# A change to a kernel

A Trainium2 kernel in Tile. Each change is traced through the code before it is run; then its result is given, and at the end why.

## The inputs

From the reference program:

~~~python
kernel_name = 'mk_adj_seq_d4_adj_256_b119c5'
~~~

The reference program's inputs, by name, type and shape:

~~~text
x: float32 [3327, 256]
adj: int32 [3327, 3327]
L0_gnn_Wt: float32 [64, 256]
L0_gnn_bt: float32 [64]
L0_gnn_Wa: float32 [1, 64]
L0_gnn_ba: float32 [1]
L0_gnn_Wp: float32 [256, 64]
L0_gnn_bp: float32 [256]
L0_gnn_gamma: float32 [256]
L0_gnn_beta: float32 [256]
L1_gnn_w_qkv: float32 [256, 768]
L1_gnn_w_proj: float32 [256, 256]
L1_gnn_b_proj: float32 [256]
L1_gnn_w1: float32 [256, 1024]
L1_gnn_b1: float32 [1024]
L1_gnn_w2: float32 [1024, 256]
L1_gnn_b2: float32 [256]
L1_gnn_g1: float32 [256]
L1_gnn_be1: float32 [256]
L1_gnn_g2: float32 [256]
L1_gnn_be2: float32 [256]
L2_gnn_w_qkv: float32 [256, 768]
L2_gnn_w_proj: float32 [256, 256]
L2_gnn_b_proj: float32 [256]
L2_gnn_w1: float32 [256, 1024]
L2_gnn_b1: float32 [1024]
L2_gnn_w2: float32 [1024, 256]
L2_gnn_b2: float32 [256]
L2_gnn_g1: float32 [256]
L2_gnn_be1: float32 [256]
L2_gnn_g2: float32 [256]
L2_gnn_be2: float32 [256]
L3_gnn_w_qkv: float32 [256, 768]
L3_gnn_w_proj: float32 [256, 256]
L3_gnn_b_proj: float32 [256]
L3_gnn_w1: float32 [256, 1024]
L3_gnn_b1: float32 [1024]
L3_gnn_w2: float32 [1024, 256]
L3_gnn_b2: float32 [256]
L3_gnn_g1: float32 [256]
L3_gnn_be1: float32 [256]
L3_gnn_g2: float32 [256]
L3_gnn_be2: float32 [256]
~~~

## The kernel

This version passes the check below. Parts that the changes do not touch are left out, as marked.

~~~python
from contextlib import ExitStack
import concourse.bass as bass
import concourse.tile as tile
from concourse import mybir
from concourse.masks import make_identity
from concourse._compat import with_exitstack
FP = mybir.dt.float32
BF = mybir.dt.bfloat16
I32 = mybir.dt.int32
U32 = mybir.dt.uint32
AF = mybir.ActivationFunctionType
ALU = mybir.AluOpType
AX = mybir.AxisListType
PSUM = bass.MemoryType.PSUM
DRAM = bass.MemoryType.DRAM
P = 128
N = 3327
D = 256
HEADS = 8
HD = D // HEADS
FF = 1024
H0 = 64
LAYERS = (1, 2, 3)
EPS = 1e-5
NEG0 = -9000000000000000.0
NEG = -1e30
SCALE = HD ** -0.5
NB = (N + P - 1) // P
NP = NB * P
LAST = N - (NB - 1) * P
ROWS = [P] * (NB - 1) + [LAST]
GROUPS = [list(range(g, min(g + 4, NB))) for g in range(0, NB, 4)]
FIN = [list(range(a, z)) for a, z in ((0, 4), (4, 8), (8, 12), (12, 16), (16, 20), (20, 23), (23, 25), (25, 26))]
CAPS = [34, 23, 22, 21, 20, 19, 19, 18, 18, 17, 17, 17, 16, 16, 15, 15, 15, 14, 14, 13, 13, 12, 12, 11, 10, 9]
LW = 40
BINS = 64
SEGS = 13
SEGW = 256
CAND = SEGS * 8
NODE = 2 * D + CAND + 1
KVW = 2 * D + 1
SLW = 2 * D + 16
SG = 4
SLOTS = 12
AHEAD = 3
NODES = 4
EARLY = 3
FH = FF // P // 2
ORDER = list(range(NB - 2, -1, -1)) + [NB - 1]
CHUNKS = [ORDER[k:k + 2][::-1] for k in range(0, NB - 2, 2)] + [[0], [NB - 1]]
@with_exitstack
def kernel_body(ctx: ExitStack, tc: tile.TileContext, ins, out: bass.AP):
    nc = tc.nc
    def wt(L, name):
        return ins[f"L{L}_gnn_{name}"]
    const = ctx.enter_context(tc.tile_pool(name="const", bufs=1))
    dram = ctx.enter_context(tc.tile_pool(name="dram", bufs=1, space=DRAM))
    small = ctx.enter_context(tc.tile_pool(name="small", bufs=4))
    ident = const.tile([P, P], FP, name="ident")
    make_identity(nc, ident)
    ident_bf = const.tile([P, P], BF, name="ident_bf")
    nc.vector.tensor_copy(ident_bf, ident)
    ones = const.tile([P, P], FP, name="ones")
    nc.vector.memset(ones, 1.0)
    zeros_bf = const.tile([1, 2 * P], BF, name="zeros_bf")
    nc.vector.memset(zeros_bf, 0.0)
    mhalf = const.tile([P, 4], FP, name="mhalf")
    nc.vector.memset(mhalf, -0.5)
    kv_dr = {L: dram.tile([NP, KVW if L == 1 else 2 * D], FP, name=f"kv{L}") for L in LAYERS}
    node_dr = dram.tile([NP, NODE], FP, name="node")
    cand_dr = dram.tile([NP, CAND + 1], FP, name="cand")
    q_dr = {L: dram.tile([P, NB, D], FP, name=f"q{L}") for L in LAYERS[1:]}
    perm = const.tile([P, NB], U32, name="perm")
    pv = const.tile([P, 3, 16], FP, name="pv")
    pf = const.tile([P, NB], FP, name="permf")
    lists = ctx.enter_context(tc.tile_pool(name="lists", bufs=1))
    idx = lists.tile([P, NB, LW], U32, name="idx")
    bias = lists.tile([P, NB, LW], FP, name="bias")
    found = lists.tile([P, NB, 2], FP, name="found")
    segb = lists.tile([P, SEGS, 8], FP, name="segb")
    for s in range(SEGS):
        nc.gpsimd.memset(segb[:, s, :], float(s * SEGW))
    wq_pool = ctx.enter_context(tc.tile_pool(name="wq", bufs=1))
    def load_wq(L):
        t = wq_pool.tile([P, 2, 3 * D], FP, tag="wq", name=f"wq{L}")
        nc.scalar.dma_start(t, wt(L, "w_qkv").rearrange("(c p) n -> p c n", p=P))
        return t
    brow = const.tile([6, D], FP, name="brow")
    b3 = const.tile([6, 3, D], BF, name="b3")
    bsum = const.tile([3, 6, D], BF, name="bsum")
    ones3 = const.tile([3, P], BF, name="ones3")
    nc.vector.memset(ones3, 1.0)
    def bias_rows():
        for k in range(3):
            nc.vector.tensor_copy(b3[:, k, :], brow)
            if k < 2:
                nc.vector.tensor_sub(brow, brow, b3[:, k, :])
        for k in range(3):
            nc.sync.dma_start(bsum[k:k + 1, :, :], b3[:, k, :])
    def variances(views, name):
        n = len(views)
        mv = small.tile([P, 4, 2], FP, tag="mv", name=f"mv_{name}")
        for j, v in enumerate(views):
            st = small.tile([P, 6], FP, tag="st", name=f"st_{name}_{j}")
            nc.vector.bn_stats(st, v)
            nc.vector.bn_aggr(mv[:, j, :], st)
        r = small.tile([P, 4], FP, tag="rsig", name=f"rsig_{name}")
        nc.vector.tensor_scalar(r[:, :n], mv[:, :n, 1], EPS, None, ALU.add)
        return mv, r
    def powers(r, n):
        nc.gpsimd.tensor_tensor(r[:, :n], r[:, :n], mhalf[:, :n], ALU.pow)
    def moments(views, name):
        mv, r = variances(views, name)
        powers(r, len(views))
        return mv, r
    def normed(pool, views, mv, rs, name):
        n = len(views)
        nm = small.tile([P, 4], FP, tag="nmu", name=f"nmu_{name}")
        nc.vector.scalar_tensor_tensor(nm[:, :n], mv[:, :n, 0], -1.0, rs[:, :n], ALU.mult, ALU.mult)
        xns = []
        for j, v in enumerate(views):
            xn = pool.tile([P, D], FP, tag="xn", name=f"xn_{name}_{j}")
            nc.scalar.activation(xn, v, AF.Identity, bias=nm[:, j:j + 1], scale=rs[:, j:j + 1])
            xns.append(xn)
        return xns
    def turned(psum, dst, xns, gain, shift, name):
        pb = psum(f"pn_{name}").rearrange("p (c r) -> p c r", c=2)
        w = len(xns) * P
        for j, xn in enumerate(xns):
            for c in range(2):
                nc.tensor.transpose(pb[:, c, j * P:(j + 1) * P], xn[:, c * P:(c + 1) * P], ident)
        for c in range(2):
            nc.scalar.activation(dst[:, c, :w], pb[:, c, :w], AF.Identity,
                                 bias=shift[:, c:c + 1], scale=gain[:, c:c + 1])
    def norm_T(pool, psum, dst, views, gain, shift, name):
        mv, rs = moments(views, name)
        for j0 in range(0, len(views), 2):
            js = slice(j0, min(j0 + 2, len(views)))
            xns = normed(pool, views[js], mv[:, js, :], rs[:, js], f"{name}_{j0}")
            turned(psum, dst[:, :, j0 * P:], xns, gain, shift, f"{name}_{j0}")
    def gains(L, k):
        return pv[:, L - 1, 4 * k:4 * k + 2], pv[:, L - 1, 4 * k + 2:4 * k + 4]
    def qkv_rows(pool, psum, wq, hT, L, name):
        pk = psum(f"pk_{name}")
        for c in range(2):
            nc.tensor.matmul(pk, hT[:, c, :], wq[:, c, D:], start=(c == 0), stop=(c == 1))
        kv = pool.tile([P, 2 * D], FP, tag="kv", name=f"kvr_{name}")
        nc.scalar.copy(kv, pk)
        pq = psum(f"pq_{name}")
        for c in range(2):
            nc.tensor.matmul(pq[:, :D], hT[:, c, :], wq[:, c, :D], start=(c == 0), stop=(c == 1))
        q = pool.tile([P, D], FP, tag="qr", name=f"qr_{name}")
        nc.scalar.copy(q, pq[:, :D])
        return kv, q
    nodes_ = {}
    def node_rows(b):
        if b not in nodes_:
            nodes_[b] = lists.tile([P, NODE], FP, tag="node", bufs=NODES, name=f"node_{b}")
        nc.gpsimd.indirect_dma_start(
            out=nodes_[b], out_offset=None, in_=node_dr[:, :],
            in_offset=bass.IndirectOffsetOnAxis(ap=perm[:, b:b + 1], axis=0))
    def node_cand(b):
        nodes_[b] = lists.tile([P, NODE], FP, tag="node", bufs=NODES, name=f"node_{b}")
        nc.gpsimd.indirect_dma_start(
            out=nodes_[b][:, 2 * D:], out_offset=None, in_=cand_dr[:, :],
            in_offset=bass.IndirectOffsetOnAxis(ap=perm[:, b:b + 1], axis=0))
    def node_list(b):
# ... lines 168 to 171 left out
        cg = lists.tile([P, CAND], FP, tag="cg", bufs=2, name=f"cg_{b}")
        nc.vector.scalar_tensor_tensor(cg, cd, 0.0, segb.rearrange("p s k -> p (s k)"), ALU.is_gt, ALU.mult)
        nc.vector.tensor_add(cg, cg, cd)
        ls = lists.tile([P, LW], FP, tag="ls", bufs=2, name=f"ls_{b}")
        for k in range(nr):
            nc.vector.max(out=ls[:, 8 * k:8 * k + 8], in_=cg)
            if k < nr - 1:
                nc.vector.match_replace(out=cg, in_to_replace=ls[:, 8 * k:8 * k + 8], in_values=cg, imm_value=0.0)
        em = lists.tile([P, LW], FP, tag="em", bufs=2, name=f"em_{b}")
        own = lists.tile([P, 1], FP, tag="own", bufs=1, name=f"own_{b}")
# ... lines 182 to 188 left out
    with ExitStack() as st:
        l0 = st.enter_context(tc.tile_pool(name="l0", bufs=1))
        l0w = st.enter_context(tc.tile_pool(name="l0w", bufs=2))
        ps_t = st.enter_context(tc.tile_pool(name="ps_t", bufs=2, space=PSUM))
        ps_a = st.enter_context(tc.tile_pool(name="ps_a", bufs=2, space=PSUM))
        ps_g = st.enter_context(tc.tile_pool(name="ps_g", bufs=4, space=PSUM))
        def big(name):
            return ps_g.tile([P, 512], FP, tag="g", name=name)
        x0 = l0.tile([P, NB, D], FP, name="x0")
        wt_raw = l0.tile([H0, D], FP, name="wt_raw")
        nc.scalar.dma_start(wt_raw, ins["L0_gnn_Wt"])
        wp_raw = l0.tile([P, 2, H0], FP, name="wp_raw")
        nc.scalar.dma_start(wp_raw, ins["L0_gnn_Wp"].rearrange("(c p) h -> p c h", p=P))
        nrow = 3 * D + 2 * H0 + 1
        row = l0w.tile([1, nrow], FP, tag="aT", bufs=3, name="row")
        o = 0
        for name, n in (("gamma", D), ("beta", D), ("bp", D), ("bt", H0), ("Wa", H0), ("ba", 1)):
            src = ins[f"L0_gnn_{name}"]
            nc.scalar.dma_start(row[:, o:o + n], src if len(src.shape) == 2 else src[None, :])
            o += n
        nc.vector.memset(x0[96:P, NB - 1, :], 0.0)
        for g, blocks in enumerate(GROUPS):
            full = [i for i in blocks if ROWS[i] == P]
            nc.sync.dma_start(x0[:, full[0]:full[0] + len(full), :],
                              ins["x"][full[0] * P:(full[-1] + 1) * P, :].rearrange("(k p) d -> p k d", p=P))
        for p0, p1 in ((0, 112), (112, LAST)):
            nc.sync.dma_start(x0[p0:p1, NB - 1, :], ins["x"][(NB - 1) * P + p0:(NB - 1) * P + p1, :])
        a32s, abfs = {}, {}
        def load(i):
            a32s[i] = l0w.tile([P, N], I32, tag="a32", bufs=3, name=f"a32_{i}")
            r = ROWS[i]
            for p0, p1 in (((0, P),) if r == P else ((0, 112), (112, r))):
                nc.sync.dma_start(a32s[i][p0:p1], ins["adj"][i * P + p0:i * P + p1, :])
        def cast(i):
            r = ROWS[i]
            abfs[i] = l0w.tile([P, NP], BF, tag="abf", bufs=3, name=f"abf_{i}")
            nc.gpsimd.memset(abfs[i][:, N:], 0.0)
            if r < P:
                nc.gpsimd.memset(abfs[i][96:P, :], 0.0)
            nc.scalar.copy(abfs[i][:r, :N], a32s.pop(i)[:r])
# ... lines 229 to 231 left out
        cols = l0.tile([P, P], FP, name="cols")
# ... lines 233 to 243 left out
        it_i = l0.tile([P, P], I32, name="it_i")
        nc.gpsimd.iota(it_i, pattern=[[1, P]], base=0, channel_multiplier=0)
        it = l0.tile([P, P], FP, name="it")
        nc.vector.tensor_copy(it, it_i)
        pid_i = l0.tile([P, 1], I32, name="pid_i")
        nc.gpsimd.iota(pid_i, pattern=[[0, 1]], base=0, channel_multiplier=1)
        pid = l0.tile([P, 1], FP, name="pid")
        nc.vector.tensor_copy(pid, pid_i)
        tri = l0.tile([P, P], BF, name="tri")
        nc.vector.tensor_scalar(tri, it, pid, None, ALU.is_gt)
        low = l0.tile([BINS, BINS], FP, name="low")
        nc.vector.tensor_scalar(low, it[:BINS, :BINS], pid[:BINS], None, ALU.is_lt)
        ones_bf = l0.tile([P, P], BF, name="ones_bf")
        nc.vector.memset(ones_bf, 1.0)
        num = l0.tile([P, SEGS, SEGW], BF, name="num")
# ... lines 259 to 262 left out
        oh = l0.tile([P, NB, BINS], BF, name="oh")
        r1 = l0.tile([P, NB], FP, name="r1")
        seen = l0.tile([P, BINS], BF, name="seen")
        nc.gpsimd.memset(seen, 0.0)
        wtT = l0.tile([P, 2, H0], FP, name="wtT")
        wpT = l0.tile([H0, D], FP, name="wpT")
# ... lines 269 to 274 left out
        rowb = l0.tile([P, nrow], FP, name="rowb")
# ... lines 276 to 284 left out
        h_sb = l0w.tile([P, NB, H0], FP, tag="aT", bufs=3, name="h_sb")
        rest = l0w.tile([P, NB, H0], FP, tag="aT", bufs=3, name="h_rest")
        hs = l0.tile([P, NB, 3 * H0 + 1], BF, name="hs")
        nc.vector.memset(hs[:, :, 3 * H0:], 1.0)
        PAIRS = [list(range(b, b + 2)) for b in range(0, NB, 2)]
        xTs = {}
        def x_turned(m):
            xTs[m] = l0w.tile([P, 2, 2 * P], FP, tag="hT0", name=f"xT_{m}")
            pb = big(f"px_{m}").rearrange("p (c r) -> p c r", c=2)
            for j, i in enumerate(PAIRS[m]):
                for c in range(2):
                    nc.tensor.transpose(pb[:, c, j * P:(j + 1) * P], x0[:, i, c * P:(c + 1) * P], ident)
            nc.scalar.copy(xTs[m], pb)
        def h_rows(m):
# ... lines 299 to 305 left out
            nc.vector.tensor_add(h_sb[:, bs, :], ph[:, :2 * H0].rearrange("p (b h) -> p b h", b=2),
                                 bt_b[:, None, :].to_broadcast([P, 2, H0]))
            if m % 2 == 0 and m < len(PAIRS) - 1:
                return
            bs = slice(2 * m - 2 * (m % 2), 2 * m + 2)
# ... lines 311 to 314 left out
            nc.vector.tensor_copy(hs[:, bs, 2 * H0:3 * H0], rest[:, bs])
        for m in range(len(PAIRS)):
            x_turned(m)
            h_rows(m)
        allb = [P, NB, H0]
        nc.vector.tensor_mul(rest, h_sb, wa_b[:, None, :].to_broadcast(allb))
        s = l0.tile([P, NB], FP, name="s")
        nc.vector.tensor_reduce(s, rest, AX.X, ALU.add)
        nc.vector.tensor_scalar(s, s, ba_b, None, ALU.add)
        nc.vector.scalar_tensor_tensor(s, s, 0.2, s, ALU.mult, ALU.max)
        ph = big("phsum")
        for i in range(NB):
            r = ROWS[i]
            nc.tensor.matmul(ph[:, :H0], ones[:r, :], h_sb[:r, i, :], start=(i == 0), stop=(i == NB - 1))
        hsum = l0.tile([P, H0], FP, name="hsum")
# ... lines 330 to 332 left out
        def finish(f):
            blocks = FIN[f]
            n = len(blocks)
            b0 = blocks[0]
            acc = accs.pop(f)
            def sv(name):
                t = l0w.tile([P, 4], FP, tag=name, name=f"{name}_{f}")
                return t[:, :n]
            dc = small.tile([P, 4], FP, tag="dc", name=f"dc_{f}")
# ... lines 342 to 363 left out
            hn = l0w.tile([P, 4, H0], FP, tag="hn", name=f"hn_{f}")[:, :n]
# ... lines 365 to 375 left out
            t = l0w.tile([P, 4, BINS], FP, tag="t3", name=f"cnt_{f}")
# ... lines 377 to 385 left out
            t3 = l0w.tile([P, 4, H0], FP, tag="t3", name=f"t3_{f}")[:, :n]
# ... lines 387 to 395 left out
            nT = l0w.tile([H0, 4 * P], FP, tag="nT", bufs=1, name=f"nT_{f}")
# ... lines 397 to 399 left out
            for j0 in range(0, n, 2):
                m = min(2, n - j0)
                ps = big(f"pp_{f}_{j0}").rearrange("p (b d) -> p b d", d=D)
                for j in range(j0, j0 + m):
                    nc.tensor.matmul(ps[:, j - j0, :], nT[:, j * P:(j + 1) * P], wpT, start=True, stop=True)
                pps.append((j0, m, ps))
            yield
            for j0, m, ps in pps:
# ... lines 408 to 414 left out
            nm = small.tile([P, 4], FP, tag="nmu", name=f"nm0_{f}")
# ... lines 416 to 428 left out
            for j0 in range(0, n, 2):
# ... lines 430 to 432 left out
                hT = l0w.tile([P, 2, 2 * P], FP, tag="hT0", name=f"hT0_{f}_{j0}")
                turned(big, hT, xns, *gains(1, 0), f"q1_{f}_{j0}")
                yield
                for j in range(len(xns)):
                    i = b0 + j0 + j
                    kv, q = qkv_rows(l0w, big, wq1, hT[:, :, j * P:(j + 1) * P], 1, f"1_{i}")
# ... lines 439 to 442 left out
        def order():
            pc = big("pc_tot")
            nc.tensor.matmul(pc[:BINS, :P], seen, ones_bf, start=True, stop=True)
            cnt = l0.tile([BINS, P], FP, name="cntc")
            nc.vector.tensor_copy(cnt, pc[:BINS, :P])
            pb = big("pc_base")
            nc.tensor.matmul(pb[:, :BINS], cnt, low, start=True, stop=True)
            base = l0.tile([P, BINS], FP, name="base")
            nc.vector.tensor_copy(base, pb[:, :BINS])
            rest = l0w.tile([P, NB, BINS], FP, tag="aT", bufs=3, name="o_base")
            nc.vector.tensor_mul(rest, oh, base[:, None, :].to_broadcast([P, NB, BINS]))
            rank = l0.tile([P, NB], FP, name="rank")
            nc.vector.tensor_reduce(rank, rest, AX.X, ALU.add)
            nc.vector.tensor_add(rank, rank, r1)
            nc.sync.dma_start(kv_dr[1][:, 2 * D:KVW].rearrange("(k p) o -> p (k o)", p=P), rank)
            yield
            rk_i = l0.tile([P, 2, NB], I32, name="rk_i")
            nc.vector.tensor_copy(rk_i[:, 0, :], rank)
            nc.vector.tensor_scalar(rk_i[:, 1, :], rk_i[:, 0, :], 7, None, ALU.arith_shift_right)
            nc.vector.tensor_scalar(rk_i[:, 0, :], rk_i[:, 0, :], P - 1, None, ALU.bitwise_and)
            rk = l0.tile([P, 2, NB], FP, name="rk")
            nc.vector.tensor_copy(rk, rk_i)
            one_hi = l0.tile([P, NB, NB], BF, name="one_hi")
            nc.vector.tensor_tensor(one_hi, rk[:, 1, :, None].to_broadcast([P, NB, NB]),
                                    it[:, None, :NB].to_broadcast([P, NB, NB]), ALU.is_equal)
            ids = l0.tile([P, NB, 2, NB], BF, name="ids")
            nc.vector.tensor_scalar(ids[:, :, 0, :], one_hi, pid, None, ALU.mult)
            nc.vector.tensor_tensor(ids[:, :, 1, :], one_hi, it[:, :NB, None].to_broadcast([P, NB, NB]), ALU.mult)
            yield
            one_lo = l0w.tile([P, NB, P], BF, tag="aT", bufs=3, name="one_lo")
            pp = big("pp_perm")
            half = NB // 2
            for k0 in range(0, NB, half):
                bs = slice(k0, k0 + half)
                nc.vector.tensor_tensor(one_lo[:, bs], rk[:, 0, bs, None].to_broadcast([P, half, P]),
                                        it[:, None, :].to_broadcast([P, half, P]), ALU.is_equal)
                for k in range(k0, k0 + half):
                    nc.tensor.matmul(pp[:, :2 * NB], one_lo[:, k, :], ids[:, k, :, :].rearrange("p a b -> p (a b)"),
                                     start=(k == 0), stop=(k == NB - 1))
                yield
            lo_sb = l0.tile([P, 2, NB], FP, name="lo_sb")
            nc.vector.tensor_copy(lo_sb, pp[:, :2 * NB].rearrange("p (a b) -> p a b", a=2))
            nc.vector.scalar_tensor_tensor(pf, lo_sb[:, 1, :], float(P), lo_sb[:, 0, :], ALU.mult, ALU.add)
            nc.vector.tensor_copy(perm, pf)
            for b in ORDER[:EARLY]:
                node_cand(b)
            yield
            yield
            for b in ORDER[:EARLY]:
                node_list(b)
                yield
        under = []
        def steps(k):
            for _ in range(k):
                for e in list(under):
                    if next(e, 0) == 0:
                        under.remove(e)
        aTs, cands = {}, {}
        last_of = {b[-1]: f for f, b in enumerate(FIN)}
        first_of = {b[0]: f for f, b in enumerate(FIN)}
        in_fin = {i: (f, j) for f, b in enumerate(FIN) for j, i in enumerate(b)}
        def gains_in():
            pt = big("pt_cols")
            nc.tensor.transpose(pt[:, :P], cols, ident)
            nc.vector.tensor_copy(pv, pt[:, :48].rearrange("p (l k) -> p l k", l=3))
        gains_in()
        bias_rows()
        for i in range(NB):
            if i > 2:
                load(i)
            cast(i)
            abf = abfs.pop(i)
            aT = l0w.tile([P, NB, P], BF, tag="aT", bufs=3, name=f"aT_{i}")
            for k0 in range(0, NB, 8):
                kn = min(8, NB - k0)
                pt = ps_t.tile([P, 8, P], BF, tag="pt", name=f"pt_{i}_{k0}")
                for m in range(kn):
                    nc.tensor.transpose(pt[:, m, :], abf[:, (k0 + m) * P:(k0 + m + 1) * P], ident_bf)
                nc.scalar.activation(aT[:, k0:k0 + kn, :], pt[:, :kn, :], AF.Sign)
            pa = ps_a.tile([P, 512], FP, tag="acc", name=f"pa_{i}")
            for k in range(NB):
                nc.tensor.matmul(pa[:, :3 * H0 + 1], aT[:, k, :], hs[:, k, :],
                                 start=(k == 0), stop=(k == NB - 1))
            cand = l0w.tile([P, CAND + 1], FP, tag="cand", name=f"cand_{i}")
            ab3 = abf.rearrange("p (s c) -> p s c", s=SEGS)
            nc.vector.tensor_mul(ab3, ab3, num)
            for m in range(SEGS):
                nc.vector.max(out=cand[:, 8 * m:8 * m + 8], in_=ab3[:, m, :])
            f, j = in_fin[i]
            if j == 0:
                accs[f] = l0w.tile([P, 4, 3 * H0 + 1], FP, tag="acc", name=f"acc_{f}")
            nc.scalar.copy(accs[f][:, j, :], pa[:, :3 * H0 + 1])
            nc.scalar.copy(cand[:, CAND:], accs[f][:, j, 3 * H0:])
            nc.sync.dma_start(cand_dr[i * P:(i + 1) * P, :], cand)
            nc.sync.dma_start(node_dr[i * P:(i + 1) * P, 2 * D:], cand)
            if i in last_of:
                under.append(finish(last_of[i]))
                if i <= FIN[-3][-1]:
                    while under:
                        steps(1)
                else:
                    next(under[-1])
        under.append(order())
        while under:
            steps(1)
    with ExitStack() as st:
        keep = st.enter_context(tc.tile_pool(name="keep", bufs=1))
        wts = st.enter_context(tc.tile_pool(name="wts", bufs=1))
        work = st.enter_context(tc.tile_pool(name="work", bufs=2))
        slots = st.enter_context(tc.tile_pool(name="slots", bufs=SLOTS))
        ps_g = st.enter_context(tc.tile_pool(name="ps2_g", bufs=4, space=PSUM))
        ps_o = st.enter_context(tc.tile_pool(name="ps2_o", bufs=2, space=PSUM))
        ps_q = st.enter_context(tc.tile_pool(name="ps2_q", bufs=1, space=PSUM))
        def gen(name):
            return ps_g.tile([P, 512], FP, tag="g", name=name)
        x_sb = keep.tile([P, NB, D], FP, name="x_sb")
        qws = [ps_q.tile([P, 512], FP, name=f"qw{k}") for k in range(2)]
        def node_x(b):
            nc.scalar.copy(x_sb[:, b, :], nodes_[b][:, :D])
        def load_weights(L):
            w = {}
            for name, c, n in (("w_proj", 2, D), ("w1", 2, FF), ("w2", 8, D)):
                w[name] = wts.tile([P, c, n], FP, tag=name, name=f"{name}_{L}")
                nc.sync.dma_start(w[name], wt(L, name).rearrange("(c p) n -> p c n", p=P))
            return w
        def tail(L, w, wqn, blocks, oT):
            n = len(blocks)
            b0 = blocks[0]
            tag = f"{L}_{b0}"
            xi = x_sb[:, b0:b0 + n, :]
            views = [x_sb[:, b, :] for b in blocks]
            pp = gen(f"pp_{tag}").rearrange("p (b d) -> p b d", d=D)
            nc.tensor.matmul(pp[:, :n, :], ones3,
                             bsum[:, 2 * L - 2, None, :].to_broadcast([3, n, D]), start=True, stop=False)
            for j in range(n):
                for c in range(2):
                    nc.tensor.matmul(pp[:, j, :], oT[:, c, j * P:(j + 1) * P], w["w_proj"][:, c, :],
                                     start=False, stop=(c == 1 and j == n - 1))
            yield 1
            nc.vector.tensor_add(xi, xi, pp[:, :n, :])
            mv, rs = variances(views, f"f{tag}")
            yield 2
            powers(rs, n)
            yield AHEAD - 1
            xns = normed(work, views, mv, rs, f"f{tag}")
            yield 1
            fT = work.tile([P, 2, 2 * P], FP, tag="fT", name=f"fT_{tag}")
            turned(gen, fT, xns, *gains(L, 1), f"f{tag}")
            yield 1
            pd = None
            while hidden:
                yield 1
            hidden.append(tag)
            for h in range(2):
                gT = work.tile([P, FH, 2 * P], FP, tag="gT", name=f"gT_{tag}_{h}")
                for f0 in range(0, FH, 2):
                    pu = gen(f"pu_{tag}_{h}_{f0}").rearrange("p (a r) -> p a r", a=2)
                    for a in range(2):
                        f = h * FH + f0 + a
                        for c in range(2):
                            nc.tensor.matmul(pu[:, a, :n * P], w["w1"][:, c, f * P:(f + 1) * P],
                                             fT[:, c, :n * P], start=(c == 0), stop=(c == 1))
                    for a in range(2):
                        f = h * FH + f0 + a
                        nc.scalar.activation(gT[:, f0 + a, :n * P], pu[:, a, :n * P], AF.Gelu_apprx_tanh,
                                             bias=pv[:, L - 1, 8 + f:9 + f])
                yield 1
                if h == 0:
                    pd = gen(f"pd_{tag}").rearrange("p (b d) -> p b d", d=D)
                    nc.tensor.matmul(pd[:, :n, :], ones3,
                                     bsum[:, 2 * L - 1, None, :].to_broadcast([3, n, D]), start=True, stop=False)
                for j in range(n):
                    for f in range(FH):
                        nc.tensor.matmul(pd[:, j, :], gT[:, f, j * P:(j + 1) * P], w["w2"][:, h * FH + f, :],
                                         start=False, stop=(h == 1 and f == FH - 1 and j == n - 1))
                if h == 0:
                    yield 1
            hidden.remove(tag)
            yield 1
            nc.vector.tensor_add(xi, xi, pd[:, :n, :])
            if L == LAYERS[-1]:
                yield 2
                for b in blocks:
                    r = ROWS[b]
                    nc.gpsimd.indirect_dma_start(
                        out=out, out_offset=bass.IndirectOffsetOnAxis(ap=perm[:r, b:b + 1], axis=0),
                        in_=x_sb[:r, b, :], in_offset=None)
                return
            mv, rs = variances(views, f"h{tag}")
            yield 2
            powers(rs, n)
            yield AHEAD - 1
            xns = normed(work, views, mv, rs, f"h{tag}")
            yield 1
            hT = work.tile([P, 2, 2 * P], FP, tag="fT", name=f"hT_{tag}")
            turned(gen, hT, xns, *gains(L + 1, 0), f"h{tag}")
            yield 1
            for j, b in enumerate(blocks):
                kv, q = qkv_rows(work, gen, wqn, hT[:, :, j * P:(j + 1) * P], L + 1, f"{L + 1}_{b}")
                nc.sync.dma_start(kv_dr[L + 1][b * P:(b + 1) * P, :], kv)
                nc.sync.dma_start(q_dr[L + 1][:, b, :], q)
                if j < n - 1:
                    yield 1
        def cuts(b):
            n = -(-CAPS[b] // SG)
            at = [CAPS[b] * k // n for k in range(n + 1)]
            return list(zip(at[:-1], at[1:]))
        class Attend:
            def __init__(self, L, b):
                self.L, self.b, self.tag, self.S = L, b, f"{L}_{b}", CAPS[b]
                self.cuts = cuts(b)
                self.tiles = []
                self.vdone = 0
                w = qws[ORDER.index(b) % 2]
                self.qp = w[:, :D]
                self.pw = w[:, 512 - max(D, self.S * HEADS):512].rearrange("p (s h) -> p s h", h=HEADS)
            def load_q(self):
                if self.L == LAYERS[0]:
                    self.q = nodes_[self.b][:, D:2 * D]
                else:
                    self.q = work.tile([P, D], FP, tag="q", bufs=3, name=f"q_{self.tag}")
                    nc.sync.dma_start(self.q, q_dr[self.L][:, self.b, :])
            def place_q(self):
                nc.scalar.copy(self.qp, self.q)
            def gather(self, g):
                a, z = self.cuts[g]
                t = slots.tile([P, SG, SLW], FP, tag="slot", name=f"sl_{self.tag}_{g}")
                w = KVW if self.L == LAYERS[0] else 2 * D
                for k in range(a, z):
                    nc.gpsimd.indirect_dma_start(
                        out=t[:, k - a, :w], out_offset=None, in_=kv_dr[self.L][:, :],
                        in_offset=bass.IndirectOffsetOnAxis(ap=idx[:, self.b, k:k + 1], axis=0))
                self.tiles.append(t)
            def scores(self, g):
                a, z = self.cuts[g]
                n = z - a
                if g == 0:
                    self.sc = work.tile([P, LW, HEADS], FP, tag="sc", name=f"sc_{self.tag}")
                if self.L == LAYERS[0]:
                    nc.scalar.copy(idx[:, self.b, a:z], self.tiles[g][:, :n, 2 * D])
                kq = self.tiles[g][:, :n, :D]
                nc.vector.tensor_mul(kq, kq, self.qp[:, None, :].to_broadcast([P, n, D]))
                nc.vector.tensor_reduce(self.sc[:, a:z, :],
                                        kq.rearrange("p s (h d) -> p s h d", h=HEADS), AX.X, ALU.add)
            def exps(self):
                S = self.S
                scs = self.sc[:, :S, :]
                nc.vector.tensor_add(scs, scs, bias[:, self.b, :S, None].to_broadcast([P, S, HEADS]))
                mx = work.tile([P, HEADS], FP, tag="mx", name=f"mx_{self.tag}")
                nc.vector.tensor_reduce(mx, scs.rearrange("p s h -> p h s"), AX.X, ALU.max)
                nc.vector.tensor_sub(scs, scs, mx[:, None, :].to_broadcast([P, S, HEADS]))
                nc.scalar.activation(scs, scs, AF.Exp, scale=SCALE)
            def shares(self):
                S = self.S
                scs = self.sc[:, :S, :]
                sm = work.tile([P, HEADS], FP, tag="sm", name=f"sm_{self.tag}")
                nc.vector.tensor_reduce(sm, scs.rearrange("p s h -> p h s"), AX.X, ALU.add)
                nc.vector.reciprocal(sm, sm)
                nc.vector.tensor_mul(self.pw[:, :S, :], scs, sm[:, None, :].to_broadcast([P, S, HEADS]))
                self.po = ps_o.tile([P, 2, P], FP, tag="po", name=f"po_{self.tag}")
                nc.tensor.matmul(self.po.rearrange("p c r -> p (c r)"), zeros_bf[:, :P], zeros_bf,
                                 start=True, stop=False)
            def values(self, oT, j):
                g = self.vdone
                a, z = self.cuts[g]
                n = z - a
                t = self.tiles[g]
                vv = t[:, :n, D:2 * D].rearrange("p s (h d) -> p s h d", h=HEADS)
                nc.vector.tensor_mul(vv, vv, self.pw[:, a:z, :, None].to_broadcast([P, n, HEADS, HD]))
                for k in range(n):
                    for c in range(2):
                        nc.tensor.matmul(self.po[:, c, :], t[:, k, D + c * P:D + (c + 1) * P], ident,
                                         is_transpose=True, start=False,
                                         stop=(a + k == self.S - 1 and c == 1))
                self.vdone += 1
                if self.vdone < len(self.cuts):
                    return False
                nc.scalar.copy(oT[:, :, j * P:(j + 1) * P], self.po)
                return True
        place = {b: (m, j) for m, blocks in enumerate(CHUNKS) for j, b in enumerate(blocks)}
        tails = []
        hidden = []
        def turn():
            for e in list(tails):
                e[0] -= 1
                if e[0] <= 0:
                    e[0] = next(e[1], None)
                    if e[0] is None:
                        tails.remove(e)
        def layer(L):
            w = load_weights(L)
            wqn = load_wq(L + 1) if L < LAYERS[-1] else None
            att = [Attend(L, b) for b in ORDER]
            todo = [(a, g) for a in att for g in range(len(a.cuts))]
            turns = len(todo)
            held = 0
            sent = 0
            oTs = {}
            left = [len(c) for c in CHUNKS]
            first = L == LAYERS[0]
            if first:
                for b in ORDER[:EARLY]:
                    node_rows(b)
                    node_x(b)
            att[0].load_q()
            att[0].place_q()
            att[1].load_q()
            att[1].place_q()
            before = None
            def part(a):
                m, j = place[a.b]
                if m not in oTs:
                    oTs[m] = work.tile([P, 2, 2 * P], FP, tag="oT", name=f"oT_{L}_{m}")
                if a.values(oTs[m], j):
                    left[m] -= 1
                    if not left[m]:
                        tails.append([1, tail(L, w, wqn, CHUNKS[m], oTs.pop(m))])
            now = 0
            for k, a in enumerate(att):
                n = len(a.cuts)
                if k + 2 < NB:
                    att[k + 2].load_q()
                for g in range(n):
                    if first and g == 0:
                        if k + EARLY < NB:
                            node_rows(ORDER[k + EARLY])
                        if EARLY <= k + 2 < NB:
                            node_list(ORDER[k + 2])
                            node_x(ORDER[k + 2])
                    while sent < turns and held < SLOTS and sent - now <= AHEAD:
                        todo[sent][0].gather(todo[sent][1])
                        sent += 1
                        held += 1
                    a.scores(g)
                    if g == n - 1:
                        a.exps()
                        if k + 2 < NB:
                            att[k + 2].place_q()
                    turn()
                    if k == NB - 1:
                        turn()
                    if before is not None:
                        if g == 0:
                            before.shares()
                        goal = max(g + 1, -(-len(before.cuts) * (g + 1) // max(n - 1, 1)))
                        while before.vdone < min(goal, len(before.cuts)):
                            part(before)
                            held -= 1
                    now += 1
                before = a
            before.shares()
            while before.vdone < len(before.cuts):
                part(before)
                turn()
            while tails:
                turn()
        with tc.manual_schedule():
            for L in LAYERS:
                layer(L)
        capr = keep.tile([P, 3, NB], FP, name="capr")
        for m, c in enumerate(CAPS):
            nc.gpsimd.memset(capr[:, 0, m:m + 1], float(c))
            nc.gpsimd.memset(capr[:, 2, m:m + 1], float((c + 7) // 8 * 8))
        nc.gpsimd.memset(capr[:, 1, :], 1.0)
        pad = keep.tile([P, 1], FP, name="pad")
        nc.vector.tensor_scalar(pad, pf[:, NB - 1:], float(N), None, ALU.is_lt)
        nc.vector.tensor_copy(capr[:, 1, NB - 1:], pad)
        f1 = keep.tile([P, NB], FP, name="f1")
        f2 = keep.tile([P, NB], FP, name="f2")
        dg_ = found[:, :, 1]
        nc.vector.tensor_sub(f1, capr[:, 2, :], found[:, :, 0])
        nc.vector.tensor_tensor(f1, f1, dg_, ALU.not_equal)
        nc.vector.tensor_tensor(f2, dg_, capr[:, 0, :], ALU.is_gt)
        nc.vector.tensor_add(f1, f1, f2)
        nc.vector.tensor_tensor(f2, dg_, capr[:, 1, :], ALU.is_lt)
        nc.vector.tensor_add(f1, f1, f2)
        fl = keep.tile([P, 2], FP, name="fl")
        nc.vector.tensor_reduce(fl[:, 0:1], f1, AX.X, ALU.add)
        pfl = gen("pfl")
        nc.tensor.matmul(pfl[0:1, 0:1], fl[:, 0:1], ones[:, 0:1], start=True, stop=True)
        flag = const.tile([1, 1], I32, name="flag")
        nc.vector.tensor_scalar(flag, pfl[0:1, 0:1], 0.5, None, ALU.is_gt)
    general(tc, nc, ins, out, node_dr, flag, const, dram, ident, ones3, mhalf, pv, bsum)
def general(tc, nc, ins, out, node_dr, flag, const, dram, ident, ones3, mhalf, pv, bsum):
    fv = nc.values_load(flag[0:1, 0:1], min_val=0, max_val=1)
    adjp = dram.tile([NP, NP], I32, name="adjp")
    xg = dram.tile([NP, D], FP, name="xg")
    kTg = dram.tile([2, P, NP], FP, name="kTg")
    qTg = dram.tile([2, P, NP], FP, name="qTg")
    vg = dram.tile([NP, D], FP, name="vg")
    with tc.If(fv != 0), ExitStack() as st:
        gk = st.enter_context(tc.tile_pool(name="gk", bufs=1))
        gw = st.enter_context(tc.tile_pool(name="gw", bufs=1))
        ps = st.enter_context(tc.tile_pool(name="gps", bufs=2, space=PSUM))
        zero = gk.tile([P, NB], I32, name="zero")
        nc.vector.memset(zero, 0)
        nc.sync.dma_start(adjp[0:N, 0:N], ins["adj"])
        nc.sync.dma_start(adjp[:, N:NP].rearrange("(k p) c -> p (k c)", p=P), zero)
        nc.sync.dma_start(adjp[N:NP, :].rearrange("a (k p) -> p (a k)", p=P), zero)
        nc.sync.dma_start(xg[:, :], node_dr[:, :D])
        def norm(x, gain, shift, dst):
            s6 = gw.tile([P, 6], FP, tag="s6", name="s6")
            mv = gw.tile([P, 2], FP, tag="gmv", name="gmv")
            rs = gw.tile([P, 1], FP, tag="grs", name="grs")
            nc.vector.bn_stats(s6, x)
            nc.vector.bn_aggr(mv, s6)
            nc.gpsimd.tensor_scalar(rs, mv[:, 1:2], EPS, None, ALU.add)
            nc.gpsimd.tensor_tensor(rs, rs, mhalf[:, :1], ALU.pow)
            xn = gw.tile([P, D], FP, tag="gxn", name="gxn")
            nc.vector.tensor_scalar(xn, x, mv[:, 0:1], rs, ALU.subtract, ALU.mult)
            pt = ps.tile([P, 512], FP, tag="a", name="gpt")
            for c in range(2):
                nc.tensor.transpose(pt[:, c * P:(c + 1) * P], xn[:, c * P:(c + 1) * P], ident)
                nc.scalar.activation(dst[:, c, :], pt[:, c * P:(c + 1) * P], AF.Identity,
                                     bias=shift[:, c:c + 1], scale=gain[:, c:c + 1])
        for L in LAYERS:
            wq, wp, w1, w2 = (gk.tile([P, c, n], FP, tag=name, name=f"g{name}{L}") for name, c, n in (
                ("w_qkv", 2, 3 * D), ("w_proj", 2, D), ("w1", 2, FF), ("w2", 8, D)))
            for t, name in ((wq, "w_qkv"), (wp, "w_proj"), (w1, "w1"), (w2, "w2")):
                nc.sync.dma_start(t, ins[f"L{L}_gnn_{name}"].rearrange("(c p) n -> p c n", p=P))
            l = L - 1
            with tc.For_i(0, NP, P) as r0:
                x = gw.tile([P, D], FP, tag="gx", name="gx")
                nc.sync.dma_start(x, xg[bass.ds(r0, P), :])
                hT = gw.tile([P, 2, P], FP, tag="ghT", name="ghT")
                norm(x, pv[:, l, 0:2], pv[:, l, 2:4], hT)
                for which, dst in ((0, qTg), (1, kTg)):
                    for m in range(2):
                        pq = ps.tile([P, 512], FP, tag="b", name="gpq")
                        for c in range(2):
                            o = which * D + m * P
                            nc.tensor.matmul(pq[:, :P], wq[:, c, o:o + P], hT[:, c, :],
                                             start=(c == 0), stop=(c == 1))
                        t = gw.tile([P, P], FP, tag="gt", name="gt")
                        nc.vector.tensor_copy(t, pq[:, :P])
                        nc.sync.dma_start(dst[m, :, bass.ds(r0, P)], t)
                pq = ps.tile([P, 512], FP, tag="b", name="gpv")
                for c in range(2):
                    nc.tensor.matmul(pq[:, :D], hT[:, c, :], wq[:, c, 2 * D:], start=(c == 0), stop=(c == 1))
                t = gw.tile([P, D], FP, tag="gt2", name="gt2")
                nc.vector.tensor_copy(t, pq[:, :D])
                nc.sync.dma_start(vg[bass.ds(r0, P), :], t)
            kT = gk.tile([P, 2, NP], FP, tag="gkT", name=f"gkT{L}")
            for m in range(2):
                nc.sync.dma_start(kT[:, m, :], kTg[m, :, :])
            v = gk.tile([P, NB, D], FP, tag="gv", name=f"gv{L}")
            nc.sync.dma_start(v, vg.rearrange("(k p) d -> p k d", p=P))
            with tc.For_i(0, NP, P) as r0:
                ai = gw.tile([P, NP], I32, tag="gai", name="gai")
                nc.sync.dma_start(ai, adjp[bass.ds(r0, P), :])
                bi = gw.tile([P, NP], FP, tag="gbi", name="gbi")
                nc.vector.tensor_scalar(bi, ai, 0, NEG, ALU.is_equal, ALU.mult)
                x = gw.tile([P, D], FP, tag="gx", name="gx2")
                nc.sync.dma_start(x, xg[bass.ds(r0, P), :])
                qT = gw.tile([P, 2, P], FP, tag="gqT", name="gqT")
                for m in range(2):
                    nc.sync.dma_start(qT[:, m, :], qTg[m, :, bass.ds(r0, P)])
                o = gw.tile([P, D], FP, tag="go", name="go")
                for h in range(HEADS):
                    hg, p0 = h // 4, h % 4 * HD
                    sc = gw.tile([P, NP], FP, tag="gsc", name="gsc")
                    for c0 in range(0, NP, 512):
                        cw = min(512, NP - c0)
                        pq = ps.tile([P, 512], FP, tag="b", name="gps_s")
                        nc.tensor.matmul(pq[:, :cw], qT[p0:p0 + HD, hg, :], kT[p0:p0 + HD, hg, c0:c0 + cw],
                                         start=True, stop=True)
                        nc.vector.tensor_add(sc[:, c0:c0 + cw], pq[:, :cw], bi[:, c0:c0 + cw])
                    mx = gw.tile([P, 1], FP, tag="gmx", name="gmx")
                    nc.vector.tensor_reduce(mx, sc, AX.X, ALU.max)
                    nc.vector.tensor_scalar(sc, sc, mx, None, ALU.subtract)
                    nc.scalar.activation(sc, sc, AF.Exp, scale=SCALE)
                    sm = gw.tile([P, 1], FP, tag="gsm", name="gsm")
                    nc.vector.tensor_reduce(sm, sc, AX.X, ALU.add)
                    nc.vector.reciprocal(sm, sm)
                    po = ps.tile([P, 512], FP, tag="c", name="gpo")
                    for k0 in range(0, NB, 4):
                        kn = min(4, NB - k0)
                        pt = ps.tile([P, 512], FP, tag="a", name="gpe")
                        for j in range(kn):
                            nc.tensor.transpose(pt[:, j * P:(j + 1) * P],
                                                sc[:, (k0 + j) * P:(k0 + j + 1) * P], ident)
                        eT = gw.tile([P, 512], FP, tag="geT", name="geT")
                        nc.scalar.copy(eT[:, :kn * P], pt[:, :kn * P])
                        for j in range(kn):
                            nc.tensor.matmul(po[:, :HD], eT[:, j * P:(j + 1) * P],
                                             v[:, k0 + j, h * HD:(h + 1) * HD],
                                             start=(k0 + j == 0), stop=(k0 + j == NB - 1))
                    nc.vector.tensor_scalar(o[:, h * HD:(h + 1) * HD], po[:, :HD], sm, None, ALU.mult)
                pt = ps.tile([P, 512], FP, tag="a", name="gpt2")
                for c in range(2):
                    nc.tensor.transpose(pt[:, c * P:(c + 1) * P], o[:, c * P:(c + 1) * P], ident)
                oT = gw.tile([P, 2 * P], FP, tag="goT", name="goT")
                nc.vector.tensor_copy(oT, pt[:, :2 * P])
                pp = ps.tile([P, 512], FP, tag="b", name="gpp")
# ... lines 937 to 940 left out
                fT = gw.tile([P, 2, P], FP, tag="ghT", name="gfT")
                norm(x, pv[:, l, 4:6], pv[:, l, 6:8], fT)
                gT = gw.tile([P, FF // P, P], FP, tag="ggT", name="ggT")
                for f in range(FF // P):
                    pu = ps.tile([P, 512], FP, tag="b", name="gpu")
# ... lines 946 to 949 left out
                pd = ps.tile([P, 512], FP, tag="c", name="gpd")
# ... lines 951 to 957 left out
_LN = ["w_qkv", "w_proj", "b_proj", "w1", "b1", "w2", "b2", "g1", "be1", "g2", "be2"]
_INS = ["x", "adj"] + [f"L0_gnn_{n}" for n in _L0] + [f"L{i}_gnn_{n}" for i in (1, 2, 3) for n in _LN]
def kernel(**inputs):
# ... lines 961 to 967 left out
    for name in _INS:
        a = _np.ascontiguousarray(inputs[name])
        arrays[f"in_{name}_dram"] = a
        ins[name] = nc.dram_tensor(f"in_{name}_dram", a.shape, _mybir.dt.from_np(a.dtype), kind="ExternalInput").ap()
    out = nc.dram_tensor("out_0_dram", (N, D), _mybir.dt.float32, kind="ExternalOutput").ap()
# ... lines 973 to 977 left out
~~~

## The check

Each version is built for the chip and then run in the instruction-level simulator with its race detector on. The run must end, and the outputs must be finite and agree with the reference within bounds. A version can fail by a data race, a semaphore race, a deadlock, NaN or inf, wrong values, a read of memory that it has not written, or a refusal by the build. The simulator fills memory that was never written with NaN and refuses most reads of bytes that still belong to an earlier tile. Tile gives a tile its slot at its first write; tiles of one tag take their slots in the order in which the code first writes them, while other ready work may be reordered; a deadlock over slots is found when the kernel is built. The race detector takes semaphore waits and drains, with what follows from them, as order. Queue order serves between TensorE's matmuls and transposes, except in the row-tile case below; on another engine it does not order a compute instruction's write after an earlier compute instruction's read, whatever the distance. It also counts as data races, when nothing orders them, two engines on one PSUM bank and 32-partition quadrant, reads included; two matmuls from different row tiles of one tiling mode into one bank and quadrant; and two Pool instructions in which different Q7 cores both read or both write the same 16 partitions, the cores being counted from each operand's start partition. A wait on an engine's compute instruction covers its earlier compute instructions. Most reads of SBUF or PSUM bytes last written under another tensor's name are refused, padding included.

## Change 1, to the kernel above

~~~diff
--- before.py
+++ after.py
@@ -781,10 +781,10 @@
                     turn()
                     if k == NB - 1:
                         turn()
-                    if before is not None:
-                        if g == 0:
+                    if before is not None and g > 0:
+                        if g == 1:
                             before.shares()
-                        goal = max(g + 1, -(-len(before.cuts) * (g + 1) // max(n - 1, 1)))
+                        goal = max(g, -(-len(before.cuts) * g // (n - 1)))
                         while before.vdone < min(goal, len(before.cuts)):
                             part(before)
                             held -= 1
~~~

### Trace

1. The single hunk is in `layer`. It moves `before.shares()` from g == 0 to g == 1, skips g == 0, and changes `goal`. It touches the PSUM banks `qw0`/`qw1` (`qp`, `pw`), tags `po`, `sm`, `slot`, `oT`, `g`, `fT`, `gT`, the `held` count and the turn at which each `tail` starts.

2. Is the divisor `n - 1` ever zero? `n = ceil(CAPS/4)`. ORDER is 24, 23, ..., 0, 25. CAPS 10, 11, 12, 12 give n=3 for blocks 24 to 21. Blocks 20 to 12 give 4, blocks 11 to 4 give 5, blocks 3 to 1 give 6, block 0 gives 9 and block 25 gives 3. The minimum is 3, so g=1 always exists and `shares()` is always called.

3. Does `before` finish within the block? At g=n-1, goal = ceil(len·(n-1)/(n-1)) = len.
- len 3, n 3: old 2, 3; new g1: 2, g2: 3.
- len 3, n 4: old 1, 2, 3; new 1, 2, 3 at g=1..3.
- len 9, n 3: old 5, 9; new 5, 9 at g=1, 2.
- len 6, n 9: new goal is max(g, ...), so it ends at g=6 against g=5.
The new goal at g equals the old goal at g-1, so everything shifts by one trip.

4. Can `a.scores(g)` find `self.tiles[g]` missing? Gathers need `held < 12` and `sent - now <= 3`. At the top of trip g, the unreleased groups of `before` plus g+1 own groups must fit in 12.
- Block 25 after block 0: g0 9+1, g1 9+2=11, g2 4+3; all three were already gathered, at held 12.
- Block 0 after block 1 (len 6): g1 6+2; g=8 holds 0+9.
All fit, and each gather reuses a slot whose `values` was emitted earlier.

5. Does `place_q` overwrite `pw`? `qws[ORDER.index(b) % 2]` puts att[k] and att[k+2] on one bank and `before` = att[k-1] on the other. At g == n-1 of block k, `att[k + 2].place_q()` writes columns 0:256 of k's bank. `before` reads `pw` in the other bank, so the new last-trip `values` is not touched by it.

6. The other bank holds `qp` of att[k+1], written at the end of block k-1, and `pw` of att[k-1] at `512 - max(D, S*8)`. For S ≤ 32 that is 256:512, disjoint from `qp`. For block 0, S=34 gives the start 240, and `shares` writes `pw[:, :34, :]` = columns 240:512. Block 0 is k=24, k+2=26 is not below NB, so no `place_q` follows in that layer. The next layer's `att[0].place_q()` comes after all its values. No live `qp` is overlapped.

7. Bank conflict: ScalarE `place_q` for att[k+1] against VectorE `shares`/`values` of att[k-1], in one tensor. The Trainium skill, "PSUM — Partial Sum Buffer", counts this as a collision even on disjoint columns. The accesses keep their emitted order, only further apart. Tile serializes two engines on one bank within a tensor. The next `place_q` into that bank is at the end of block k+1, after the last `values`.

8. Tag `sc` (bufs 2): sc of k is first written at g=0, and sc of k-1 is read at g=1. The slot of k-1 is wanted only by k+1 at its g=0, later. Tag `po` (bufs 2) has one tile live at a time, copied out by g=n-1. `oT` is allocated in `part` and read at the tail's first step, one turn after it is appended.

9. Tag `g` has 4 slots under `manual_schedule`. Tail timeline in turns from append: t1 pp written, t2 read; t7 pn; t8 pu, pu; t9 pd opened; t10 pu, pu; t11 end of w2; t12 pd read; t17 pn; t18, t19 pk/pq. Long-lived tiles are pp (one turn) and pd (t9 to t12); the others are read within their step. `hidden` keeps a second tail out until t11. At worst two pd, or pd and pp, are live.

10. Slots come from a free pool, so the held tiles leave room for the transients. Spacing between tails is 6 to 12 turns as before, since each start shifts by one turn. The exception is the end: k=25 turns twice per trip. Chunk [2,1] still completes inside block 0. Chunk [0] now appends after g=2 of block 25. Chunk [25] appends at the third final `part`, two turns later; before the change the gap was four.

11. Two tails A, B with offset 2: A pp t1–2, B pp t3–4; A `fT` t7, B `fT` t9, both bufs of `fT`. B waits on `hidden` from t10, enters at t11 or t12 and reads its fT until about t14. A's `hT` at t17 takes the slot freed at t10. `mv`/`rsig` (bufs 4): the tail of [2,1] began about nine turns before A, so three are live at most. `xn` (bufs 2): A writes one at t6 and it is read at t7; B writes at t8. The earlier tail writes two at its t16, about A's t7, and in `turn` it runs before A. Count: appended at g=6 of block 0; turns g7, g8, then six, giving t8 when A is appended. Its t16 is A's t8 and B's t6: three `xn` are written in one turn, read only in the next.

12. That is two slots for three tiles. B's `normed` activation on ScalarE waits for a slot freed by the older tail's `turned` transposes on TensorE, emitted a turn later. Those transposes need only the older xns and a `g` slot. Ahead of them on TensorE sit A's t8 matmuls, emitted before B's `normed`. They do not need B's activation, so there is no cycle there. A's t9 matmuls follow them. Forecast: this `xn` wait is the riskiest point; it resolves, though a builder deadlock is possible.

Verdict before the run: it passes the check (chance of passing: 57 in 100).

### Result

The version deadlocked.

~~~text
DeadlockException: Deadlock detected!
Tile fT_1_25_9486 (needed by I-9490, InstActivation from kernel.py::133) is waiting for a slot of tag 'fT' of pool 'work' (bufs=2); all of that tag's slots are held by fT_1_0_9441, hT_1_1_9472.
Tile pu_1_0_1_0_9505 (needed by I-9506, InstMatmult from kernel.py::603) is waiting for a slot of tag 'g' of pool 'ps2_g' (bufs=4); all of that tag's slots are held by pd_1_0_9480, pk_2_1_9492, pn_f1_25_9487, pq_2_1_9497.
If the tiles on a line above must be live at the same time, raise bufs= for their tag or give some of them another tag.
  line 973, in kernel: with _tile.TileContext(nc) as tc:
~~~

## Trying a fix

ScalarE stops at I-9490, which writes `fT_1_25`: `fT_1_0` and `hT_1_1` hold both `fT` slots. TensorE stops at `pu_1_0_1_0`: `pk_2_1`, `pq_2_1` and `pn_f1_25` are emptied by ScalarE behind or at I-9490, `pd_1_0` later. With `goal` and `shares()` shifted, tails [0] and [25] start 8 and 10 turns after [1, 2]. At turn 17 of [1, 2], its `hT` is written, needed to turn 19; [0]'s `fT` is needed to 18; [25] writes a third. Step 11 missed that trio. [25] must wait before filling tiles. A third 2,048-byte buffer likely does not fit: printed SBUF tiles, padded, total about 212,800 bytes of the about 208 KiB usable. Waiting before `normed` also removes step 12's third `xn`.

~~~diff
--- before.py
+++ after.py
@@ -585,4 +585,6 @@
             powers(rs, n)
             yield AHEAD - 1
+            while hidden:
+                yield 1
             xns = normed(work, views, mv, rs, f"f{tag}")
             yield 1
~~~

Tail [25] now finds [0] in `hidden` at turn 16, writes `xn` at 19 and `fT` at 20, after the last emitted uses of `fT_1_0` and `hT_1_1`. Two `fT` and two `xn` tiles then suffice. Its `mv` and `rsig` live to turn 19, three of four slots. Other tails start at least six turns apart and should not wait. A left-out line or a later layer could still hide a second fault, but the count favours passing. Chance of passing: 86 in 100.

The patched version passed the check.

The pass confirms that the deadlock is gone; it does not single out the fall in `fT` from the fall in `xn`, and the patched version was not run on a chip. The patch cures the fault and keeps the change whole. It gives up the overlap of tail [25]'s `normed` and `turned` with [0]'s feed-forward. By count, one extra `turn()` before the last `part(before)` would also do.

## Why change 1 failed

The rule comes from the code and the message: a tile beyond its tag's `bufs` waits for a release, and the wait cannot end if that release is queued behind the waiting instruction, directly or, as here, behind another engine's instruction that waits in turn for work behind it. Before the change the three last tails started 7 and then 4 turns apart. Tail [25] then filled its `fT` one turn after the last readers of [0]'s `fT` were emitted, so two slots sufficed.

On a chip. The build stops while the instructions are being ordered, so no program exists and nothing reaches a chip.

The trace in hindsight. Step 11 went wrong: "A `fT` t7, B `fT` t9, both bufs of `fT`". It counted two tails on that tag and used the third only for `mv`, `rsig` and `xn`. Its own offset, t16 of the older tail at A's t8 and B's t6, puts that tail's `hT` one turn later, together with B's `fT`. The line `hT = work.tile(..., tag="fT", ...)` shows that they share two slots.

Step 10 assumed "the held tiles leave room for the transients", which fails once ScalarE stalls. Its spacing of "6 to 12 turns" is 7 to 13. It rightly excepted the end from "each start shifts by one turn": chunk [0] shifts by two and chunk [25] does not shift. Step 11's "about nine turns" is eight and its "about A's t7" is t8, as its own later count shows, and the chunk is [1, 2].

Step 12 found a real excess on `xn`, but the message does not name it. In the patched version tail [25] writes its `xn` only at turn 19 of [1, 2], two turns after that tail's own pair is read, so by count the excess is gone.

To carry over. When a change shifts the turns at which interleaved generators start, lay all live generators on one turn axis, above all at the drain, and count live tiles per tag against `bufs`, including tiles of another name that share the tag. For each excess tile, check whether the release it waits for is queued behind the waiting instruction, directly or through a wait on another engine or another tag.
